# Rework of the first-layer-times-adapter product (G): computed transposed in two 512-column groups, turned back on the TensorEngine, with new semaphores and bank 6/7 scheduling

A Trainium2 kernel in raw Bass, reviewed for correctness before it was run.

## The reference

~~~python
import numpy as np
import jax
import jax.numpy as jnp
def _softmax(x, axis=-1):
    return jax.nn.softmax(x, axis=axis)
def _gelu(x):
    return jax.nn.gelu(x, approximate=True)
def _silu(x):
    return jax.nn.silu(x)
def _sigmoid(x):
    return jax.nn.sigmoid(x)
def _layernorm(x, axis=-1, eps=1e-05):
    m = jnp.mean(x, axis=axis, keepdims=True)
    v = jnp.var(x, axis=axis, keepdims=True)
    return (x - m) / jnp.sqrt(v + eps)
def _scatter_add(tgt, idx, src, axis=0):
    return tgt.at[idx].add(src)
def _segment_sum(src, seg, n):
    return jax.ops.segment_sum(src, seg, n)
kernel_name = 'mk_cond_resid_d2_seqx_r4_6747dd'
def setup_inputs(seed: int=0):
    np.random.seed(seed)
    _w = jnp.asarray
    def _rec_inputs():
        import jax
        import jax.numpy as jnp
        _rk = jax.random.key(seed)
        x = -0.000125 + 0.9999 * jax.random.normal(jax.random.fold_in(_rk, 1), (8, 256, 1024), jnp.float32)
        _lenS = 256 - jax.random.randint(jax.random.fold_in(_rk, 7), (8,), 0, max(1, 256 // 4) + 1, jnp.int32)
        _lenS2 = 256 - jax.random.randint(jax.random.fold_in(_rk, 8), (8,), 0, max(1, 256 // 4) + 1, jnp.int32)
        itok_B_0_23 = jax.random.randint(jax.random.fold_in(_rk, 11), (8,), 0, 24, jnp.int32)
        itok_B_6_15 = jax.random.randint(jax.random.fold_in(_rk, 12), (8,), 6, 16, jnp.int32)
        return (x, itok_B_0_23, itok_B_6_15)
    x, itok_B_0_23, itok_B_6_15 = _rec_inputs()
    def _L0_cond_setup():
        import jax, jax.numpy as jnp
        import numpy as np
        R = 16
        ALPHA = 32
        SCALING = ALPHA / R
        SLOTS = 32
        IN_F = 1024
        OUT_F = 1024
        B, T = (8, 256)
        key = jax.random.key(seed)
        k1, k2, k3, k4, k5, k6 = jax.random.split(key, 6)
        x = jax.random.normal(k1, (B, T, IN_F), dtype=jnp.float32)
        adapter_mapping = jax.random.randint(k2, (B,), 0, SLOTS, dtype=jnp.int32)
        W = jax.random.normal(k3, (OUT_F, IN_F), dtype=jnp.float32) * 0.02
        b = jax.random.normal(k4, (OUT_F,), dtype=jnp.float32) * 0.02
        lora_As = jax.random.normal(k5, (SLOTS, IN_F, R), dtype=jnp.float32) * 0.02
        lora_Bs = jax.random.normal(k6, (SLOTS, R, OUT_F), dtype=jnp.float32) * 0.02
        return {'x': x, 'adapter_mapping': adapter_mapping, 'W': W, 'b': b, 'lora_As': lora_As, 'lora_Bs': lora_Bs}
    _L0_cond_all = _L0_cond_setup()
    _L0_cond_in = {k: v for k, v in _L0_cond_all.items() if k in ('W', 'b', 'lora_As', 'lora_Bs')}
    del _L0_cond_all
    def _L1_cond_setup():
        import jax, jax.numpy as jnp
        import numpy as np
        B, S, D_IN, D_OUT = (4, 512, 1024, 1024)
        RANK, MAX_LORAS = (16, 32)
        key = jax.random.key(seed)
        ks = jax.random.split(key, 6)
        x = jax.random.normal(ks[0], (B, S, D_IN), dtype=jnp.float32)
        adapter_ids = jax.random.randint(ks[1], (B,), 0, MAX_LORAS)
        base_weight = jax.random.normal(ks[2], (D_OUT, D_IN), dtype=jnp.float32) * D_IN ** (-0.5)
        base_bias = jax.random.normal(ks[3], (D_OUT,), dtype=jnp.float32) * 0.01
        lora_A_w = jax.random.normal(ks[4], (MAX_LORAS, RANK, D_IN), dtype=jnp.float32) * D_IN ** (-0.5)
        lora_B_w = jax.random.normal(ks[5], (MAX_LORAS, D_OUT, RANK), dtype=jnp.float32) * RANK ** (-0.5)
        return {'x': x, 'adapter_ids': adapter_ids, 'base_weight': base_weight, 'base_bias': base_bias, 'lora_A_w': lora_A_w, 'lora_B_w': lora_B_w}
    _L1_cond_all = _L1_cond_setup()
    _L1_cond_in = {k: v for k, v in _L1_cond_all.items() if k in ('base_weight', 'base_bias', 'lora_A_w', 'lora_B_w')}
    del _L1_cond_all
    return {'x': x, 'itok_B_0_23': itok_B_0_23, 'itok_B_6_15': itok_B_6_15, 'L0_cond_W': _L0_cond_in['W'], 'L0_cond_b': _L0_cond_in['b'], 'L0_cond_lora_As': _L0_cond_in['lora_As'], 'L0_cond_lora_Bs': _L0_cond_in['lora_Bs'], 'L1_cond_base_weight': _L1_cond_in['base_weight'], 'L1_cond_base_bias': _L1_cond_in['base_bias'], 'L1_cond_lora_A_w': _L1_cond_in['lora_A_w'], 'L1_cond_lora_B_w': _L1_cond_in['lora_B_w']}
def reference(x, itok_B_0_23, itok_B_6_15, L0_cond_W, L0_cond_b, L0_cond_lora_As, L0_cond_lora_Bs, L1_cond_base_weight, L1_cond_base_bias, L1_cond_lora_A_w, L1_cond_lora_B_w):
    import jax
    import jax.numpy as jnp
    def _L0_cond_ref(x, adapter_mapping, W, b, lora_As, lora_Bs):
        import jax, jax.numpy as jnp
        import numpy as np
        R = 16
        ALPHA = 32
        SCALING = ALPHA / R
        SLOTS = 32
        IN_F = 1024
        OUT_F = 1024
        B, T = (8, 256)
        base_out = jnp.einsum('bti,oi->bto', x, W) + b
        A = lora_As[adapter_mapping]
        Bm = lora_Bs[adapter_mapping]
        lora_h = jnp.einsum('bti,bir->btr', x, A)
        lora_out = jnp.einsum('btr,bro->bto', lora_h, Bm)
        return base_out + lora_out * SCALING
    def _L1_cond_ref(x, adapter_ids, base_weight, base_bias, lora_A_w, lora_B_w):
        import jax, jax.numpy as jnp
        import numpy as np
        B, S, D_IN, D_OUT = (4, 512, 1024, 1024)
        RANK, MAX_LORAS = (16, 32)
        result = jnp.einsum('bsd,od->bso', x, base_weight) + base_bias
        A = lora_A_w[adapter_ids]
        Bw = lora_B_w[adapter_ids]
        h = jnp.einsum('bsd,brd->bsr', x, A)
        lora_out = jnp.einsum('bsr,bor->bso', h, Bw)
        result = result + lora_out
        return result.astype(x.dtype)
    x = x + _L0_cond_ref(x, itok_B_0_23, L0_cond_W, L0_cond_b, L0_cond_lora_As, L0_cond_lora_Bs)
    x = x + _L1_cond_ref(x, itok_B_6_15, L1_cond_base_weight, L1_cond_base_bias, L1_cond_lora_A_w, L1_cond_lora_B_w)
    return x
_drawn_inputs = setup_inputs
def setup_inputs(seed=0):
    import zlib
    import numpy as np
    out = dict(_drawn_inputs(seed))
    spreads = {}
    factors = {'L0_cond_b': 4.125, 'L1_cond_base_bias': 8.0}
    for name, (base, spread) in spreads.items():
        noise = np.random.default_rng([zlib.crc32(name.encode()), seed]).standard_normal(out[name].shape)
        drawn = base * np.exp(spread * noise) if base else spread * noise
        out[name] = jnp.asarray(drawn.astype(out[name].dtype))
    for name, factor in factors.items():
        out[name] = (out[name] * factor).astype(out[name].dtype)
    return out
~~~

## The kernel before

This version passed the check below.

~~~python
from contextlib import ExitStack
import concourse.bass as bass
from concourse import mybir
F32 = mybir.dt.float32
F32R = mybir.dt.float32r
I32 = mybir.dt.int32
ALU = mybir.AluOpType
ACT = mybir.ActivationFunctionType
P = 128
HALF = 512
STAGE_SLOTS = 3
BANKS_D = 6
FIRST_M = 3
DMA = 16
def lora_pair(nc, xT, W0, W1T, A0, B0T, A1T, B1, b0, b1, idx0, idx1, out):
    B, _, KT, T = xT.shape
    D = KT * P
    NH = D // HALF
    RK = A0.shape[-1]
    SLOTS = A0.shape[0]
    BR = B * RK
    assert BR == P and NH == 2 and T == 2 * P and B % 2 == 0
    QT = T // P
    STACK = 6 * RK + 2
    CHUNKS = [(0, D // 4), (D // 4, 5 * D // 8), (5 * D // 8, D)]
    NC = len(CHUNKS)
    AW = 4 * RK
    C0 = CHUNKS[0][1]
    W0_AT = 2 * AW
    AUX_ST = FIRST_M
    with ExitStack() as ctx:
        def sb(name, shape, dt):
            return ctx.enter_context(nc.sbuf_tensor(name, shape, dt))
        def sem(name):
            return ctx.enter_context(nc.semaphore(name))
        w0_hi = sb("w0_hi", [P, KT, W0_AT + D], F32R)
        w0_lo = sb("w0_lo", [P, KT, D], F32R)
        w1 = sb("w1", [P, 2 * KT * D], F32R)
        w1_hi = w1[:, 0:KT * D].rearrange("p (k n) -> p k n", k=KT)
        w1_lo = w1[:, KT * D:2 * KT * D].rearrange("p (k n) -> p k n", k=KT)
        stage = sb("stage", [P, STAGE_SLOTS, 2 * D], F32)
        a1 = sb("a1", [P, KT, 2 * BR], F32R)
        b0w = sb("b0w", [P, KT, 2 * BR + 2], F32R)
        g_all = sb("g_all", [P, KT, BR], F32)
        x_first = sb("x_first", [P, 2, KT * T], F32R)
        a0_raw = sb("a0_raw", [P, 2, KT * RK], F32)
        rows = sb("rows", [P, 2, D], F32)
        bias_sum, b1_raw = rows[:, 0, :], rows[:, 1, :]
        scratch = sb("scratch", [P, 2 * BR + 2], F32)
        s_t = sb("s_t", [P, BR], F32)
        t_diag = sb("t_diag", [P, P], F32)
        t_rows = sb("t_rows", [P, B, 2 * RK], F32)
        h_part = sb("h_part", [P, 2 * RK], F32)
        h_sum = sb("h_sum", [P, 2 * RK], F32)
        h_round = sb("h_round", [P, 2 * RK], F32R)
        h_rows = sb("h_rows", [P, 2, STACK], F32)
        ident = sb("ident", [P, P], F32)
        same_batch = sb("same_batch", [P, B, RK], F32)
        ones = sb("ones", [P, P], F32)
        b0_raw = sb("b0_raw", [P, KT], F32)
        t_sum = sb("t_sum", [P, 1], F32)
        r_dram = nc.dram_tensor("r_rows", (BR, 2, D), F32, kind="Internal").ap()
        b1_dram = nc.dram_tensor("b1_rows", (BR, 2, D), F32, kind="Internal").ap()
        idx = sb("idx", [1, 2 * B], I32)
        rb = w1[0:STACK, 0:B * D].rearrange("p (b n) -> p b n", b=B)
        at = B * D
        x_second = w1[:, at:at + 2 * KT * T].rearrange("p (s n) -> p s n", s=2)
        at += 2 * KT * T
        h_stack = [w1[0:STACK, at + q * P:at + (q + 1) * P] for q in range(2)]
        at += 2 * P
        c_hl = w1[0:B, at:at + 2 * D].rearrange("p (s n) -> p s n", s=2)
        at += 2 * D
        assert at <= 2 * KT * D
        x_hi = [v[:, 0, :].rearrange("p (k t) -> p k t", k=KT) for v in (x_first, x_second)]
        x_lo = [v[:, 1, :].rearrange("p (k t) -> p k t", k=KT) for v in (x_first, x_second)]
        r_hl = a1[:, :, :].rearrange("p k n -> p (k n)").rearrange("p (s n) -> p s n", s=2)
        b1_hl = b0w[:, :, :].rearrange("p k n -> p (k n)")[:, 0:2 * D].rearrange("p (s n) -> p s n", s=2)
        banks = [ctx.enter_context(nc.psum_tensor(f"bank{i}", [P, HALF], F32)) for i in range(8)]
        first_landed = [sem(f"first_landed{n}") for n in range(4)]
        w0_landed = [sem(f"w0_landed{s}") for s in range(STAGE_SLOTS)]
        w1_landed = [sem(f"w1_landed{s}") for s in range(STAGE_SLOTS)]
        lora_landed = sem("lora_landed")
        b1_landed = sem("b1_landed")
        idx_landed = sem("idx_landed")
        b0_landed = sem("b0_landed")
        bias1_landed = sem("bias1_landed")
        x_landed = [sem(f"x_landed{s}") for s in range(2)]
        a0_landed = [sem(f"a0_landed{s}") for s in range(2)]
        bounced = [sem("r_bounced"), sem("b1_bounced")]
        rb_landed = sem("rb_landed")
        stored = [sem(f"stored{s}") for s in range(2)]
        ident_made = sem("ident_made")
        masks_made = sem("masks_made")
        bias_zeroed = sem("bias_zeroed")
        diag_added = sem("diag_added")
        first_hi = sem("first_hi")
        first_lo = sem("first_lo")
        hi_made = sem("hi_made")
        lo_made = sem("lo_made")
        lora_hi = sem("lora_hi")
        lora_lo = sem("lora_lo")
        d_summed = sem("d_summed")
        d_hi = sem("d_hi")
        d_lo = sem("d_lo")
        aux_summed = sem("aux_summed")
        aux_copied = sem("aux_copied")
        aux_done = sem("aux_done")
        bias_step = sem("bias_step")
        st_step = sem("st_step")
        r_summed = sem("r_summed")
        c_summed = sem("c_summed")
        rc_hi = sem("rc_hi")
        b1_hi_made = sem("b1_hi_made")
        rc_lo = sem("rc_lo")
        ones_set = sem("ones_set")
        t_set = sem("t_set")
        t_summed = sem("t_summed")
        t_ready = sem("t_ready")
        aa_hi = sem("aa_hi")
        aa_ready = sem("aa_ready")
        x_hi_made = sem("x_hi_made")
        x_ready = sem("x_ready")
        h_summed = sem("h_summed")
        h_parted = sem("h_parted")
        h_added = sem("h_added")
        h_rounded = sem("h_rounded")
        h_rows_made = sem("h_rows_made")
        h_turned = sem("h_turned")
        h_ready = sem("h_ready")
        out_summed = sem("out_summed")
        out_copied = sem("out_copied")
        block = ctx.enter_context(nc.Block())
        LORA_AFTER = 6
        a1_raw = g_all[:, :, :].rearrange("p k n -> p (k n)")
        b0t_raw = b1_raw
        def slot_uses(k):
            return k // STAGE_SLOTS + (k % STAGE_SLOTS > 0)
        def w0_tile(part, m, k):
            at = W0_AT if part is w0_hi else 0
            return part[:, m, at + k * P:at + (k + 1) * P]
        def w0_row(part, k, m0, m1):
            at = W0_AT if part is w0_hi else 0
            return part[:, m0:m1, at + k * P:at + (k + 1) * P]
        def d_cols(part, m, lo, hi):
            at = 0 if part is w0_lo else AW if hi <= C0 else 2 * AW
            return part[:, m, at + lo:at + hi]
        CUT = D // 2
        def stage_w(k, which):
            return stage[:, k % STAGE_SLOTS, which * D:(which + 1) * D]
        def words(v):
            return v.bitcast(F32)
        @block.sync
        def _(sp):
            def load_x(s, b):
                sp.dma_start(stage[:, s, :], xT[bass.ds(b, 1), :, :, :].rearrange("b p k t -> p (b k t)")
                             ).then_inc(x_landed[s], DMA)
            for k in range(KT):
                s = k % STAGE_SLOTS
                if k >= STAGE_SLOTS:
                    sp.wait_ge(lo_made, 2 * (k - STAGE_SLOTS + 1))
                if k > 0:
                    sp.dma_start(stage_w(k, 0), W0[k * P:(k + 1) * P, :]).then_inc(w0_landed[s], DMA)
                    sp.dma_start(stage_w(k, 1), W1T[k * P:(k + 1) * P, :]).then_inc(w1_landed[s], DMA)
                else:
                    for n, (which, src, c) in enumerate(((0, W0, 0), (1, W1T, 0), (1, W1T, 1), (0, W0, 1))):
                        sp.dma_start(stage_w(0, which)[:, c * CUT:(c + 1) * CUT], src[0:P, c * CUT:(c + 1) * CUT]
                                     ).then_inc(first_landed[n], DMA)
                    sp.dma_start(idx[0:1, 0:B], idx0).then_inc(idx_landed, DMA)
                    sp.dma_start(idx[0:1, B:2 * B], idx1).then_inc(idx_landed, DMA)
                    sp.dma_start(b0_raw[:, :], b0).then_inc(b0_landed, DMA)
            sp.wait_ge(bias_zeroed, 1)
            sp.dma_start(bias_sum[0:1, :], b1).then_inc(bias1_landed, DMA)
            for s in range(2):
                last_tile = (KT - 1) // STAGE_SLOTS * STAGE_SLOTS + s
                sp.wait_ge(lo_made, 2 * (last_tile + 1))
                load_x(s, s)
            for n, (src, via) in enumerate(((r_hl, r_dram), (b1_hl, b1_dram))):
                sp.wait_ge(rc_lo, NH * (n + 1))
                sp.dma_start(via, words(src)).then_inc(bounced[n], DMA)
            sp.wait_ge(rc_lo, 3 * NH)
            for part in range(2):
                sp.dma_start(words(rb[6 * RK + part:6 * RK + part + 1, :, :]), words(c_hl[:, part, :])
                             ).then_inc(rb_landed, DMA)
            for n, via in enumerate((r_dram, b1_dram)):
                sp.wait_ge(bounced[n], DMA)
                for g, part in enumerate((0, 1, 0)):
                    r0 = (2 * g + n) * RK
                    sp.dma_start(words(rb[r0:r0 + RK, :, :]), via[:, part, :].rearrange("(b r) n -> r b n", b=B)
                                 ).then_inc(rb_landed, DMA)
            with sp.Fori(1, B // 2) as i:
                for s in range(2):
                    sp.wait_ge(x_ready, i * 2 + (s - 1))
                    load_x(s, i * 2 + s)
        RB_DMAS = 6 + 2
        @block.gpsimd
        def _(pool):
            nc.gpsimd.memset(ident[:, :], 0.0).then_inc(ident_made, 1)
            pool.wait_ge(ident_made, 1)
            nc.gpsimd.affine_select(out=ident[:, :], in_=ident[:, :], compare_op=ALU.not_equal, fill=1.0, base=0,
                                    pattern=[[-1, P]], channel_multiplier=1).then_inc(ident_made, 1)
            nc.gpsimd.memset(ones[:, :], 1.0)
            nc.gpsimd.memset(same_batch[:, :, :], 1.0).then_inc(masks_made, 1)
            pool.wait_ge(masks_made, 1)
            nc.gpsimd.affine_select(out=same_batch[:, :, :], in_=same_batch[:, :, :], compare_op=ALU.is_ge, fill=0.0,
                                    base=0, pattern=[[-RK, B], [0, RK]], channel_multiplier=1).then_inc(masks_made, 1)
            pool.wait_ge(masks_made, 2)
            nc.gpsimd.affine_select(out=same_batch[:, :, :], in_=same_batch[:, :, :], compare_op=ALU.is_ge, fill=0.0,
                                    base=RK - 1, pattern=[[RK, B], [0, RK]], channel_multiplier=-1
                                    ).then_inc(masks_made, 1)
            def adapter(b):
                return pool.value_load(idx[0:1, bass.ds(b, 1)], min_val=0, max_val=SLOTS - 1)
            pool.wait_ge(idx_landed, 2 * DMA)
            with pool.Fori(0, B) as b:
                i0, i1 = adapter(b), adapter(b + B)
                pool.dma_start(a1_raw[:, bass.ds(b * BR, BR)],
                               A1T[bass.ds(i1, 1), :, :, :].rearrange("s p k r -> p (s k r)")).then_inc(lora_landed, DMA)
                pool.dma_start(b0t_raw[:, bass.ds(b * BR, BR)],
                               B0T[bass.ds(i0, 1), :, :, :].rearrange("s p k r -> p (s k r)")).then_inc(lora_landed, DMA)
            def load_a0(s, b, free=None):
                i0 = adapter(b)
                if free is not None:
                    pool.wait_ge(aa_ready, free)
                pool.dma_start(a0_raw[:, s, :], A0[bass.ds(i0, 1), :, :, :].rearrange("s p k r -> p (s k r)")
                               ).then_inc(a0_landed[s], DMA)
            for s in range(2):
                load_a0(s, s)
            pool.wait_ge(lora_lo, 3)
            for b in range(B):
                i1 = adapter(B + b)
                pool.dma_start(b1_raw[b * RK:(b + 1) * RK, :],
                               B1[bass.ds(i1, 1), :, :].rearrange("s r n -> (s r) n")).then_inc(b1_landed, DMA)
            with pool.Fori(1, B // 2) as i:
                for s in range(2):
                    load_a0(s, i * 2 + s, i * 2 + (s - 1))
        D_PIECES = [(0, 0, C0), (0, C0, HALF)] + [(h, h * HALF, (h + 1) * HALF) for h in range(1, NH)]
        NP_D = len(D_PIECES)
        @block.scalar
        def _(act):
            def high_w(k):
                act.wait_ge(diag_added, 2 * k + 1)
                nc.scalar.copy(w0_row(w0_hi, k, 0, KT),
                               stage_w(k, 0).rearrange("p (m c) -> p m c", m=KT)).then_inc(hi_made, 1)
                act.wait_ge(diag_added, 2 * k + 2)
                nc.scalar.copy(w1_hi[:, k, :], stage_w(k, 1)).then_inc(hi_made, 1)
            def high_first():
                for n, (which, c) in enumerate(((0, 0), (1, 0), (1, 1), (0, 1))):
                    if n < 2:
                        act.wait_ge(diag_added, n + 1)
                    else:
                        act.wait_ge(first_landed[n], DMA)
                    if which == 0:
                        half = KT // 2
                        nc.scalar.copy(w0_row(w0_hi, 0, c * half, (c + 1) * half),
                                       stage_w(0, 0)[:, c * CUT:(c + 1) * CUT].rearrange("p (m c) -> p m c", m=half)
                                       ).then_inc(first_hi if n < 2 else hi_made, 1)
                    else:
                        nc.scalar.copy(w1_hi[:, 0, c * CUT:(c + 1) * CUT], stage_w(0, 1)[:, c * CUT:(c + 1) * CUT]
                                       ).then_inc(first_hi if n < 2 else hi_made, 1)
            def high_lora():
                act.wait_ge(lora_landed, 2 * B * DMA)
                for raw, to in ((a1_raw, a1), (b0t_raw, b0w)):
                    nc.scalar.copy(to[:, :, 0:BR].rearrange("p k (b r) -> p b k r", b=B),
                                   raw.rearrange("p (b k r) -> p b k r", b=B, k=KT)).then_inc(lora_hi, 1)
                act.wait_ge(b0_landed, DMA)
                nc.scalar.copy(b0w[:, :, 2 * BR], b0_raw[:, :]).then_inc(lora_hi, 1)
            def aux_copy(j):
                act.wait_ge(aux_summed, j + 1)
                if j >= 1:
                    act.wait_ge(aux_done, j)
                n = 2 * BR + 2 if j == AUX_ST else BR
                nc.scalar.copy(scratch[:, 0:n], banks[6 + j % 2][:, 0:n]).then_inc(aux_copied, 1)
            def high_d(m):
                if m >= FIRST_M:
                    act.wait_ge(d_summed, NH * (m - FIRST_M + 1))
                for h, lo, hi in D_PIECES:
                    nc.scalar.copy(d_cols(w0_hi, m, lo, hi), banks[(NH * m + h) % BANKS_D][:, lo - h * HALF:hi - h * HALF]
                                   ).then_inc(d_hi, 1)
            high_first()
            for k in range(KT):
                if k > 0:
                    high_w(k)
                if k == LORA_AFTER:
                    high_lora()
            for m in range(FIRST_M):
                aux_copy(m)
                high_d(m)
            aux_copy(AUX_ST)
            for m in range(FIRST_M, KT):
                aux_copy(m + 1)
                high_d(m)
            for h in range(NH):
                act.wait_ge(r_summed, h + 1)
                nc.scalar.mul(r_hl[:, 0, h * HALF:(h + 1) * HALF], banks[(NH * KT + h) % BANKS_D][:, :], 2.0
                              ).then_inc(rc_hi, 1)
            act.wait_ge(b1_landed, B * DMA)
            for h in range(NH):
                nc.scalar.copy(b1_hl[:, 0, h * HALF:(h + 1) * HALF], b1_raw[:, h * HALF:(h + 1) * HALF]
                               ).then_inc(rc_hi, 1)
            for h in range(NH):
                act.wait_ge(c_summed, h + 1)
                nc.scalar.copy(c_hl[:, 0, h * HALF:(h + 1) * HALF], banks[6 + h][0:B, :]).then_inc(rc_hi, 1)
            act.wait_ge(rc_lo, 3 * NH)
            def put(i, t, first):
                per = 2 * QT
                for c, (lo, hi) in enumerate(CHUNKS):
                    act.wait_ge(out_summed, (i * per + t) * NC + c + 1)
                    if c == 0 and (not first or t >= 2):
                        act.wait_ge(stored[t % 2], (i * (per // 2) + t // 2) * 2 * DMA)
                    at = AW if c == 0 and t // QT == 0 else 0
                    nc.scalar.copy(rows[:, t % 2, lo:hi], banks[NC * (t % 2) + c][:, at:at + hi - lo]
                                   ).then_inc(out_copied, 1)
                    if c > 0:
                        act.wait_ge(out_copied, (i * per + t) * NC + c + 1)
                        lo = 0 if c == 1 else lo
                        act.dma_start(out[bass.ds(i * (2 * T) + t * P, P), lo:hi], rows[:, t % 2, lo:hi]
                                      ).then_inc(stored[t % 2], DMA)
            for t in range(2 * QT):
                put(0, t, True)
            with act.Fori(1, B // 2) as i:
                for t in range(2 * QT):
                    put(i, t, False)
            for s in range(2):
                act.wait_ge(stored[s], B * QT // 2 * 2 * DMA)
        @block.vector
        def _(dve):
            def low_w(k):
                for which, landed in ((0, w0_landed), (1, w1_landed)):
                    dve.wait_ge(landed[k % STAGE_SLOTS], slot_uses(k) * DMA)
                    block_k = stage_w(k, which)[:, k * P:(k + 1) * P]
                    nc.vector.tensor_tensor(block_k, block_k, ident[:, :], ALU.add).then_inc(diag_added, 1)
                dve.wait_ge(hi_made, 2 * k + 1)
                nc.vector.tensor_tensor(w0_row(w0_lo, k, 0, KT), stage_w(k, 0).rearrange("p (m c) -> p m c", m=KT),
                                        w0_row(w0_hi, k, 0, KT), ALU.subtract).then_inc(lo_made, 1)
                dve.wait_ge(hi_made, 2 * k + 2)
                nc.vector.tensor_tensor(w1_lo[:, k, :], stage_w(k, 1), w1_hi[:, k, :], ALU.subtract
                                        ).then_inc(lo_made, 1)
            def low_first():
                dve.wait_ge(ident_made, 2)
                for which in range(2):
                    dve.wait_ge(first_landed[which], DMA)
                    block_0 = stage_w(0, which)[:, 0:P]
                    nc.vector.tensor_tensor(block_0, block_0, ident[:, :], ALU.add).then_inc(diag_added, 1)
                for n, (which, c) in enumerate(((0, 0), (1, 0), (1, 1), (0, 1))):
                    if n < 2:
                        dve.wait_ge(first_hi, n + 1)
                    else:
                        dve.wait_ge(hi_made, n - 1)
                    cols = slice(c * CUT, (c + 1) * CUT)
                    if which == 0:
                        half = KT // 2
                        m0, m1 = c * half, (c + 1) * half
                        nc.vector.tensor_tensor(w0_row(w0_lo, 0, m0, m1),
                                                stage_w(0, 0)[:, cols].rearrange("p (m c) -> p m c", m=half),
                                                w0_row(w0_hi, 0, m0, m1), ALU.subtract
                                                ).then_inc(first_lo if n < 2 else lo_made, 1)
                    else:
                        nc.vector.tensor_tensor(w1_lo[:, 0, cols], stage_w(0, 1)[:, cols], w1_hi[:, 0, cols],
                                                ALU.subtract).then_inc(first_lo if n < 2 else lo_made, 1)
            def low_lora():
                for n, (raw, to) in enumerate(((a1_raw, a1), (b0t_raw, b0w))):
                    dve.wait_ge(lora_hi, n + 1)
                    nc.vector.tensor_tensor(to[:, :, BR:2 * BR].rearrange("p k (b r) -> p b k r", b=B),
                                            raw.rearrange("p (b k r) -> p b k r", b=B, k=KT),
                                            to[:, :, 0:BR].rearrange("p k (b r) -> p b k r", b=B),
                                            ALU.subtract).then_inc(lora_lo, 1)
                dve.wait_ge(lora_hi, 3)
                nc.vector.tensor_tensor(b0w[:, :, 2 * BR + 1], b0_raw[:, :], b0w[:, :, 2 * BR],
                                        ALU.subtract).then_inc(lora_lo, 1)
            def g_add(m, j):
                dve.wait_ge(aux_copied, j + 1)
                nc.vector.tensor_tensor(g_all[:, m, :], banks[6 + j % 2][:, BR:2 * BR], scratch[:, 0:BR],
                                        ALU.add).then_inc(aux_done, 1)
            def low_d(m):
                for h, lo, hi in D_PIECES:
                    dve.wait_ge(d_hi, NP_D * m + sum(piece[0] <= h for piece in D_PIECES))
                    last = nc.vector.tensor_tensor(d_cols(w0_lo, m, lo, hi),
                                                   banks[(NH * m + h) % BANKS_D][:, lo - h * HALF:hi - h * HALF],
                                                   d_cols(w0_hi, m, lo, hi), ALU.subtract)
                    if hi == (h + 1) * HALF:
                        last.then_inc(d_lo, 1)
            def bias_add(k):
                for n, part in enumerate((w1_hi, w1_lo)):
                    if 2 * k + n == 0:
                        dve.wait_ge(bias1_landed, DMA)
                    else:
                        dve.wait_ge(bias_step, 2 * k + n)
                    nc.vector.scalar_tensor_tensor(out=bias_sum, in0=part[:, k, :], scalar=b0_raw[:, k:k + 1],
                                                   in1=bias_sum, op0=ALU.mult, op1=ALU.add).then_inc(bias_step, 1)
            def split_x(i, s, first=False):
                b = i * 2 + s
                dve.wait_ge(x_landed[s], (i + 1) * DMA)
                if not first:
                    dve.wait_ge(out_summed, (b - 1) * (QT * NC))
                raw = stage[:, s, :].rearrange("p (k t) -> p k t", k=KT)
                nc.vector.tensor_copy(x_hi[s], raw).then_inc(x_hi_made, 1)
                dve.wait_ge(x_hi_made, b + 1)
                nc.vector.tensor_tensor(x_lo[s], raw, x_hi[s], ALU.subtract).then_inc(x_ready, 1)
            def factors(i, s, first=False):
                b = i * 2 + s
                at_lo, at_hi = (0, AW // 2) if s == 0 else (AW + C0 + AW // 2, AW + C0)
                a_hi, a_lo = (w0_hi[:, :, at:at + 2 * RK] for at in (at_hi, at_lo))
                g = g_all[:, :, bass.ds(b * RK, RK)]
                a0 = a0_raw[:, s, :].rearrange("p (k r) -> p k r", k=KT)
                dve.wait_ge(a0_landed[s], (i + 1) * DMA)
                if not first:
                    dve.wait_ge(h_summed, (b - 1) * QT)
                nc.vector.tensor_copy(a_hi[:, :, 0:RK], a0).then_inc(aa_hi, 1)
                nc.vector.tensor_copy(a_hi[:, :, RK:2 * RK], g).then_inc(aa_hi, 1)
                dve.wait_ge(aa_hi, b * 2 + 2)
                nc.vector.tensor_tensor(a_lo[:, :, RK:2 * RK], g, a_hi[:, :, RK:2 * RK], ALU.subtract)
                nc.vector.tensor_tensor(a_lo[:, :, 0:RK], a0, a_hi[:, :, 0:RK], ALU.subtract).then_inc(aa_ready, 1)
            def stack_h(i, s, q):
                b = i * 2 + s
                n = b * QT + q + 1
                bank = banks[NC * q]
                at_lo, at_hi = (0, AW // 2) if s == 0 else (C0 + AW // 2, C0)
                dve.wait_ge(h_summed, n)
                nc.vector.tensor_tensor(h_part[:, :], bank[:, at_lo:at_lo + 2 * RK],
                                        t_rows[:, bass.ds(b, 1), :].rearrange("p b r -> p (b r)"), ALU.add
                                        ).then_inc(h_parted, 1)
                dve.wait_ge(h_parted, n)
                nc.vector.tensor_tensor(h_sum[:, :], bank[:, at_hi:at_hi + 2 * RK], h_part[:, :], ALU.add
                                        ).then_inc(h_added, 1)
                dve.wait_ge(h_added, n)
                nc.vector.tensor_copy(h_round[:, :], h_sum[:, :]).then_inc(h_rounded, 1)
                dve.wait_ge(h_rounded, n)
                for g in range(2):
                    nc.vector.tensor_copy(h_rows[:, q, g * 2 * RK:(g + 1) * 2 * RK], h_round[:, :])
                nc.vector.tensor_tensor(h_rows[:, q, 4 * RK:6 * RK], h_sum[:, :], h_round[:, :], ALU.subtract
                                        ).then_inc(h_rows_made, 1)
                dve.wait_ge(h_turned, n)
                nc.vector.tensor_copy(h_stack[q], banks[6 + q][0:STACK, 0:P]).then_inc(h_ready, 1)
            nc.vector.memset(bias_sum, 0.0).then_inc(bias_zeroed, 1)
            nc.vector.memset(h_rows[:, :, 6 * RK:STACK], 1.0).then_inc(ones_set, 1)
            nc.vector.memset(t_rows[:, :, :], 0.0).then_inc(t_set, 1)
            low_first()
            for k in range(KT):
                if k > 0:
                    low_w(k)
                if k == LORA_AFTER:
                    low_lora()
            for m in range(FIRST_M):
                g_add(m, m)
                low_d(m)
            dve.wait_ge(aux_copied, AUX_ST + 1)
            dve.wait_ge(masks_made, 3)
            nc.vector.tensor_tensor(s_t[:, :], scratch[:, 0:BR], scratch[:, BR:2 * BR], ALU.add).then_inc(st_step, 1)
            nc.vector.tensor_tensor(t_sum[:, :], scratch[:, 2 * BR:2 * BR + 1], scratch[:, 2 * BR + 1:2 * BR + 2],
                                    ALU.add).then_inc(aux_done, 1)
            dve.wait_ge(st_step, 1)
            nc.vector.tensor_tensor(s_t[:, :], s_t[:, :], same_batch[:, :, :].rearrange("p b r -> p (b r)"),
                                    ALU.mult).then_inc(st_step, 1)
            dve.wait_ge(aux_done, AUX_ST + 1)
            nc.vector.tensor_scalar(t_diag[:, :], ident[:, :], t_sum[:, 0:1], None, ALU.mult).then_inc(st_step, 1)
            for m in range(FIRST_M, KT):
                g_add(m, m + 1)
                if m < KT - 1:
                    for k in range(2 * (m - FIRST_M), 2 * (m - FIRST_M) + 2):
                        bias_add(k)
                else:
                    split_x(0, 0, True)
                    factors(0, 0, True)
                low_d(m)
            dve.wait_ge(t_set, 1)
            dve.wait_ge(t_summed, 1)
            nc.vector.tensor_copy(t_rows[:, :, RK:2 * RK], banks[0][:, 0:BR].rearrange("p (b r) -> p b r", b=B)
                                  ).then_inc(t_ready, 1)
            for h in range(NH):
                cols = slice(h * HALF, (h + 1) * HALF)
                dve.wait_ge(rc_hi, h + 1)
                nc.vector.scalar_tensor_tensor(out=r_hl[:, 1, cols], in0=banks[(NH * KT + h) % BANKS_D][:, :],
                                               scalar=2.0, in1=r_hl[:, 0, cols], op0=ALU.mult, op1=ALU.subtract
                                               ).then_inc(rc_lo, 1)
            for h in range(NH):
                cols = slice(h * HALF, (h + 1) * HALF)
                dve.wait_ge(rc_hi, NH + h + 1)
                nc.vector.tensor_tensor(b1_hl[:, 1, cols], b1_raw[:, cols], b1_hl[:, 0, cols], ALU.subtract
                                        ).then_inc(rc_lo, 1)
            for h in range(NH):
                cols = slice(h * HALF, (h + 1) * HALF)
                dve.wait_ge(rc_hi, 2 * NH + h + 1)
                nc.vector.tensor_tensor(c_hl[:, 1, cols], banks[6 + h][0:B, :], c_hl[:, 0, cols], ALU.subtract
                                        ).then_inc(rc_lo, 1)
            def rows_of_pair(i, first, last):
                stack_h(i, 0, 0)
                split_x(i, 1, first)
                factors(i, 1, first)
                stack_h(i, 0, 1)
                stack_h(i, 1, 0)
                if not last:
                    split_x(i + 1, 0)
                    factors(i + 1, 0)
                stack_h(i, 1, 1)
            dve.wait_ge(ones_set, 1)
            dve.wait_ge(t_ready, 1)
            rows_of_pair(0, True, False)
            with dve.Fori(1, B // 2 - 1) as i:
                rows_of_pair(i, False, False)
            rows_of_pair(B // 2 - 1, False, True)
        @block.tensor
        def _(pe):
            mm = nc.tensor.matmul
            def d_pass(m, h, k, left, right, start, stop):
                return mm(banks[(NH * m + h) % BANKS_D][:, :], w0_tile(left, m, k),
                          right[:, k, h * HALF:(h + 1) * HALF], start=start, stop=stop)
            def aux(j, m):
                if j >= 2:
                    pe.wait_ge(aux_done, j - 1)
                for k in range(KT):
                    for n, left in enumerate((w0_hi, w0_lo)):
                        last = mm(banks[6 + j % 2][:, 0:2 * BR], w0_tile(left, m, k), a1[:, k, :],
                                  start=(k == 0 and n == 0), stop=(k == KT - 1 and n == 1))
                last.then_inc(aux_summed, 1)
            for k in range(KT):
                for h in range(NH):
                    if k == 0 and h == 0:
                        pe.wait_ge(first_hi, 2)
                    else:
                        pe.wait_ge(hi_made, 2 * k + (2 if k else 1))
                    for m in range(FIRST_M):
                        d_pass(m, h, k, w0_hi, w1_hi, k == 0, False)
                for h in range(NH):
                    if k == 0 and h == 0:
                        pe.wait_ge(first_lo, 2)
                    else:
                        pe.wait_ge(lo_made, 2 * k + (2 if k else 1))
                    for m in range(FIRST_M):
                        d_pass(m, h, k, w0_hi, w1_lo, False, False)
                        d_pass(m, h, k, w0_lo, w1_hi, False, k == KT - 1)
            pe.wait_ge(lora_lo, 3)
            for m in range(FIRST_M):
                aux(m, m)
            pe.wait_ge(aux_done, AUX_ST - 1)
            for k in range(KT):
                for n in range(2):
                    last = mm(banks[6 + AUX_ST % 2][:, 0:2 * BR + 2], a1[:, k, n * BR:(n + 1) * BR], b0w[:, k, :],
                              start=(k == 0 and n == 0), stop=(k == KT - 1 and n == 1))
            last.then_inc(aux_summed, 1)
            for m in range(FIRST_M, KT):
                aux(m + 1, m)
                for h in range(NH):
                    pe.wait_ge(d_lo, NH * m + h + 1 - BANKS_D)
                    for k in range(KT):
                        d_pass(m, h, k, w0_hi, w1_hi, k == 0, False)
                        d_pass(m, h, k, w0_hi, w1_lo, False, False)
                        last = d_pass(m, h, k, w0_lo, w1_hi, False, k == KT - 1)
                    last.then_inc(d_summed, 1)
            pe.wait_ge(st_step, 3)
            pe.wait_ge(d_lo, NH * (KT - 1) + 1)
            mm(banks[0][:, 0:BR], ones[:, :], t_diag[:, :], start=True, stop=True).then_inc(t_summed, 1)
            pe.wait_ge(b1_landed, B * DMA)
            for h in range(NH):
                cols = slice(h * HALF, (h + 1) * HALF)
                bank = banks[(NH * KT + h) % BANKS_D]
                pe.wait_ge(d_lo, NH * KT + h + 1 - BANKS_D)
                mm(bank[:, :], s_t[:, :], b1_raw[:, cols], start=True, stop=False)
                for k in range(KT):
                    hi, lo = b0w[:, k, 0:BR], b0w[:, k, BR:2 * BR]
                    mm(bank[:, :], hi, w1_hi[:, k, cols], start=False, stop=False)
                    mm(bank[:, :], hi, w1_lo[:, k, cols], start=False, stop=False)
                    last = mm(bank[:, :], lo, w1_hi[:, k, cols], start=False, stop=(k == KT - 1))
                last.then_inc(r_summed, 1)
            pe.wait_ge(bias_step, 2 * KT)
            pe.wait_ge(aux_done, KT + 1)
            for h in range(NH):
                mm(banks[6 + h][0:B, :], ones[:, 0:B], bias_sum[:, h * HALF:(h + 1) * HALF], start=True, stop=True
                   ).then_inc(c_summed, 1)
            def chunk(s, q, c, ks):
                lo, hi = CHUNKS[c]
                bank = banks[NC * q + c]
                tok = slice(q * P, (q + 1) * P)
                if c > 0:
                    high = both = (2 * AW + lo, 2 * AW + hi)
                elif s == 0:
                    high, both = (0, AW + C0), (AW // 2, AW + C0)
                else:
                    high, both = (AW, 2 * AW + C0), (AW, AW + AW // 2 + C0)
                base = high[0]
                at = AW if c == 0 and s == 0 else 0
                for k in ks:
                    mm(bank[:, 0:high[1] - base], x_hi[s][:, k, tok], w0_hi[:, k, high[0]:high[1]],
                       start=(k == 0), stop=False)
                    mm(bank[:, at:at + hi - lo], x_hi[s][:, k, tok], w0_lo[:, k, lo:hi], start=False, stop=False)
                    last = mm(bank[:, both[0] - base:both[1] - base], x_lo[s][:, k, tok],
                              w0_hi[:, k, both[0]:both[1]], start=False, stop=(c == 0 and k == KT - 1))
                return last
            def rank_product(i, s, q, c):
                lo, hi = CHUNKS[c]
                at = AW if c == 0 and s == 0 else 0
                mm(banks[NC * q + c][:, at:at + hi - lo], h_stack[q],
                   w1[0:STACK, bass.ds((i * 2 + s) * D + lo, hi - lo)], start=False, stop=True,
                   skip_group_check=(c == 0)).then_inc(out_summed, 1)
            def token_tile(i, s, q, first):
                n = (i * 2 + s) * QT + q
                defer = first and s == 0
                if q == 0:
                    pe.wait_ge(x_ready, i * 2 + (s + 1))
                    pe.wait_ge(aa_ready, i * 2 + (s + 1))
                for c in range(NC):
                    if not defer:
                        pe.wait_ge(out_copied, n * NC + (c + 1 - 2 * NC))
                    if c < NC - 1:
                        last = chunk(s, q, c, range(KT))
                    if c == 0:
                        last.then_inc(h_summed, 1)
                pe.wait_ge(h_rows_made, n + 1)
                nc.tensor.transpose(banks[6 + q][0:STACK, 0:P], h_rows[:, q, :], ident[:, :]).then_inc(h_turned, 1)
                chunk(s, q, NC - 1, range(KT // 2))
                if not defer:
                    pe.wait_ge(h_ready, n + 1)
                    for c in range(NC - 1):
                        rank_product(i, s, q, c)
                chunk(s, q, NC - 1, range(KT // 2, KT))
                if not defer:
                    rank_product(i, s, q, NC - 1)
            pe.wait_ge(d_lo, NH * KT)
            pe.wait_ge(t_ready, 1)
            token_tile(0, 0, 0, True)
            pe.wait_ge(rc_lo, NH)
            token_tile(0, 0, 1, True)
            pe.wait_ge(rb_landed, RB_DMAS * DMA)
            for q in range(QT):
                pe.wait_ge(h_ready, q + 1)
                for c in range(NC):
                    rank_product(0, 0, q, c)
            for q in range(QT):
                token_tile(0, 1, q, True)
            with pe.Fori(1, B // 2) as i:
                for s in range(2):
                    for q in range(QT):
                        token_tile(i, s, q, False)
def kernel(x, itok_B_0_23, itok_B_6_15, L0_cond_W, L0_cond_b, L0_cond_lora_As, L0_cond_lora_Bs,
           L1_cond_base_weight, L1_cond_base_bias, L1_cond_lora_A_w, L1_cond_lora_B_w):
    import numpy as np
    import concourse.bacc as bacc
    from concourse.bass_utils import run_bass_kernel_spmd
    x = np.asarray(x)
    B, T, D = x.shape
    kt = D // P
    def by_partition(a, axis):
        a = np.asarray(a)
        a = np.moveaxis(a, axis, 1)
        a = a.reshape(a.shape[0], kt, P, *a.shape[2:])
        return np.moveaxis(a, 2, 1)
    ins = {
        "xT": by_partition(x, 2),
        "W0": np.asarray(L0_cond_W),
        "W1T": np.asarray(L1_cond_base_weight).T,
        "A0": by_partition(L0_cond_lora_As, 1),
        "B0T": by_partition(L0_cond_lora_Bs, 2),
        "A1T": by_partition(L1_cond_lora_A_w, 2),
        "B1": np.asarray(L1_cond_lora_B_w).transpose(0, 2, 1),
        "b0": np.asarray(L0_cond_b).reshape(kt, P).T,
        "b1": np.asarray(L1_cond_base_bias).reshape(1, D),
        "idx0": np.asarray(itok_B_0_23).reshape(1, B),
        "idx1": np.asarray(itok_B_6_15).reshape(1, B),
    }
    nc = bacc.Bacc("TRN2", target_bir_lowering=False, num_devices=1)
    arrays, args = {}, []
    for name, a in ins.items():
        a = np.ascontiguousarray(a)
        arrays[name] = a
        args.append(nc.dram_tensor(name, a.shape, mybir.dt.from_np(a.dtype), kind="ExternalInput").ap())
    out = nc.dram_tensor("out", (B * T, D), F32, kind="ExternalOutput").ap()
    lora_pair(nc, *args, out)
    r = run_bass_kernel_spmd(nc, [arrays], core_ids=[0])
    return r.results[0]["out"].reshape(B, T, D)
~~~

## The change

The old code built G one 128-row block at a time, with eight 256-column matmul groups interleaved with the D rows and a copy and an add for each. The new code computes G transposed, with the adapter factors as the stationary operand and four blocks of W0 streaming at once, so two accumulation groups of 512 columns replace the eight. The two halves go through a free staging slot, are transposed on the TensorEngine and are stored into `g_all` in two copies. New semaphores (`gt_*`, `g_ready`, `st_*`) replace the `aux_*` chain, and the wait ahead of the `t_diag` matmul is loosened to the last real user of bank 0.

~~~diff
--- before.py
+++ after.py
@@ -26,9 +26,10 @@
     NC = len(CHUNKS)
     AW = 4 * RK
     C0 = CHUNKS[0][1]
     W0_AT = 2 * AW
-    AUX_ST = FIRST_M
+    MH = KT // NH
+    assert FIRST_M <= MH
     with ExitStack() as ctx:
         def sb(name, shape, dt):
             return ctx.enter_context(nc.sbuf_tensor(name, shape, dt))
         def sem(name):
@@ -101,11 +102,14 @@
         lora_lo = sem("lora_lo")
         d_summed = sem("d_summed")
         d_hi = sem("d_hi")
         d_lo = sem("d_lo")
-        aux_summed = sem("aux_summed")
-        aux_copied = sem("aux_copied")
-        aux_done = sem("aux_done")
+        gt_summed = sem("gt_summed")
+        gt_copied = sem("gt_copied")
+        gt_turned = sem("gt_turned")
+        g_ready = sem("g_ready")
+        st_summed = sem("st_summed")
+        st_copied = sem("st_copied")
         bias_step = sem("bias_step")
         st_step = sem("st_step")
         r_summed = sem("r_summed")
         c_summed = sem("c_summed")
@@ -132,8 +136,10 @@
         block = ctx.enter_context(nc.Block())
         LORA_AFTER = 6
         a1_raw = g_all[:, :, :].rearrange("p k n -> p (k n)")
         b0t_raw = b1_raw
+        g_t = stage[:, STAGE_SLOTS - 1, 0:D]
+        G_T_AFTER = KT // STAGE_SLOTS * STAGE_SLOTS - 1
         def slot_uses(k):
             return k // STAGE_SLOTS + (k % STAGE_SLOTS > 0)
         def w0_tile(part, m, k):
             at = W0_AT if part is w0_hi else 0
@@ -262,14 +268,13 @@
                     nc.scalar.copy(to[:, :, 0:BR].rearrange("p k (b r) -> p b k r", b=B),
                                    raw.rearrange("p (b k r) -> p b k r", b=B, k=KT)).then_inc(lora_hi, 1)
                 act.wait_ge(b0_landed, DMA)
                 nc.scalar.copy(b0w[:, :, 2 * BR], b0_raw[:, :]).then_inc(lora_hi, 1)
-            def aux_copy(j):
-                act.wait_ge(aux_summed, j + 1)
-                if j >= 1:
-                    act.wait_ge(aux_done, j)
-                n = 2 * BR + 2 if j == AUX_ST else BR
-                nc.scalar.copy(scratch[:, 0:n], banks[6 + j % 2][:, 0:n]).then_inc(aux_copied, 1)
+            def copy_gt(g):
+                act.wait_ge(gt_summed, g + 1)
+                if g == 0:
+                    act.wait_ge(lo_made, 2 * (G_T_AFTER + 1))
+                nc.scalar.copy(g_t[:, g * HALF:(g + 1) * HALF], banks[6 + g][:, :]).then_inc(gt_copied, 1)
             def high_d(m):
                 if m >= FIRST_M:
                     act.wait_ge(d_summed, NH * (m - FIRST_M + 1))
                 for h, lo, hi in D_PIECES:
@@ -280,14 +285,16 @@
                 if k > 0:
                     high_w(k)
                 if k == LORA_AFTER:
                     high_lora()
-            for m in range(FIRST_M):
-                aux_copy(m)
+            copy_gt(0)
+            for m in range(FIRST_M - 1):
                 high_d(m)
-            aux_copy(AUX_ST)
+            copy_gt(1)
+            high_d(FIRST_M - 1)
+            act.wait_ge(st_summed, 1)
+            nc.scalar.copy(scratch[:, :], banks[6][:, 0:2 * BR + 2]).then_inc(st_copied, 1)
             for m in range(FIRST_M, KT):
-                aux_copy(m + 1)
                 high_d(m)
             for h in range(NH):
                 act.wait_ge(r_summed, h + 1)
                 nc.scalar.mul(r_hl[:, 0, h * HALF:(h + 1) * HALF], banks[(NH * KT + h) % BANKS_D][:, :], 2.0
@@ -365,12 +372,12 @@
                                             ALU.subtract).then_inc(lora_lo, 1)
                 dve.wait_ge(lora_hi, 3)
                 nc.vector.tensor_tensor(b0w[:, :, 2 * BR + 1], b0_raw[:, :], b0w[:, :, 2 * BR],
                                         ALU.subtract).then_inc(lora_lo, 1)
-            def g_add(m, j):
-                dve.wait_ge(aux_copied, j + 1)
-                nc.vector.tensor_tensor(g_all[:, m, :], banks[6 + j % 2][:, BR:2 * BR], scratch[:, 0:BR],
-                                        ALU.add).then_inc(aux_done, 1)
+            def store_g(g):
+                dve.wait_ge(gt_turned, g + 1)
+                nc.vector.tensor_copy(g_all[:, g * MH:(g + 1) * MH, :],
+                                      banks[7 - g][:, :].rearrange("p (m c) -> p m c", m=MH)).then_inc(g_ready, 1)
             def low_d(m):
                 for h, lo, hi in D_PIECES:
                     dve.wait_ge(d_hi, NP_D * m + sum(piece[0] <= h for piece in D_PIECES))
                     last = nc.vector.tensor_tensor(d_cols(w0_lo, m, lo, hi),
@@ -439,27 +446,28 @@
                     low_w(k)
                 if k == LORA_AFTER:
                     low_lora()
             for m in range(FIRST_M):
-                g_add(m, m)
                 low_d(m)
-            dve.wait_ge(aux_copied, AUX_ST + 1)
+            store_g(0)
+            dve.wait_ge(st_copied, 1)
             dve.wait_ge(masks_made, 3)
             nc.vector.tensor_tensor(s_t[:, :], scratch[:, 0:BR], scratch[:, BR:2 * BR], ALU.add).then_inc(st_step, 1)
             nc.vector.tensor_tensor(t_sum[:, :], scratch[:, 2 * BR:2 * BR + 1], scratch[:, 2 * BR + 1:2 * BR + 2],
-                                    ALU.add).then_inc(aux_done, 1)
+                                    ALU.add).then_inc(st_step, 1)
             dve.wait_ge(st_step, 1)
             nc.vector.tensor_tensor(s_t[:, :], s_t[:, :], same_batch[:, :, :].rearrange("p b r -> p (b r)"),
                                     ALU.mult).then_inc(st_step, 1)
-            dve.wait_ge(aux_done, AUX_ST + 1)
+            dve.wait_ge(st_step, 2)
             nc.vector.tensor_scalar(t_diag[:, :], ident[:, :], t_sum[:, 0:1], None, ALU.mult).then_inc(st_step, 1)
+            store_g(1)
             for m in range(FIRST_M, KT):
-                g_add(m, m + 1)
                 if m < KT - 1:
                     for k in range(2 * (m - FIRST_M), 2 * (m - FIRST_M) + 2):
                         bias_add(k)
                 else:
                     split_x(0, 0, True)
+                    dve.wait_ge(g_ready, NH)
                     factors(0, 0, True)
                 low_d(m)
             dve.wait_ge(t_set, 1)
             dve.wait_ge(t_summed, 1)
@@ -502,16 +510,21 @@
             mm = nc.tensor.matmul
             def d_pass(m, h, k, left, right, start, stop):
                 return mm(banks[(NH * m + h) % BANKS_D][:, :], w0_tile(left, m, k),
                           right[:, k, h * HALF:(h + 1) * HALF], start=start, stop=stop)
-            def aux(j, m):
-                if j >= 2:
-                    pe.wait_ge(aux_done, j - 1)
+            def turn_gt(g):
+                pe.wait_ge(gt_copied, NH if g == 0 else g + 1)
+                for m in range(MH):
+                    at = (g * MH + m) * P
+                    last = nc.tensor.transpose(banks[7 - g][:, m * P:(m + 1) * P], g_t[:, at:at + P], ident[:, :])
+                last.then_inc(gt_turned, 1)
+            def d_half(m, h):
+                pe.wait_ge(d_lo, NH * m + h + 1 - BANKS_D)
                 for k in range(KT):
-                    for n, left in enumerate((w0_hi, w0_lo)):
-                        last = mm(banks[6 + j % 2][:, 0:2 * BR], w0_tile(left, m, k), a1[:, k, :],
-                                  start=(k == 0 and n == 0), stop=(k == KT - 1 and n == 1))
-                last.then_inc(aux_summed, 1)
+                    d_pass(m, h, k, w0_hi, w1_hi, k == 0, False)
+                    d_pass(m, h, k, w0_hi, w1_lo, False, False)
+                    last = d_pass(m, h, k, w0_lo, w1_hi, False, k == KT - 1)
+                last.then_inc(d_summed, 1)
             for k in range(KT):
                 for h in range(NH):
                     if k == 0 and h == 0:
                         pe.wait_ge(first_hi, 2)
@@ -527,27 +540,33 @@
                     for m in range(FIRST_M):
                         d_pass(m, h, k, w0_hi, w1_lo, False, False)
                         d_pass(m, h, k, w0_lo, w1_hi, False, k == KT - 1)
             pe.wait_ge(lora_lo, 3)
-            for m in range(FIRST_M):
-                aux(m, m)
-            pe.wait_ge(aux_done, AUX_ST - 1)
+            for g in range(NH):
+                for k in range(KT):
+                    a1_hi, a1_lo = a1[:, k, 0:BR], a1[:, k, BR:2 * BR]
+                    p0_hi, p0_lo = (w0_row(part, k, g * MH, (g + 1) * MH) for part in (w0_hi, w0_lo))
+                    mm(banks[6 + g][:, :], a1_hi, p0_hi, start=(k == 0), stop=False)
+                    mm(banks[6 + g][:, :], a1_hi, p0_lo, start=False, stop=False)
+                    last = mm(banks[6 + g][:, :], a1_lo, p0_hi, start=False, stop=(k == KT - 1))
+                last.then_inc(gt_summed, 1)
+            pe.wait_ge(gt_copied, 1)
             for k in range(KT):
                 for n in range(2):
-                    last = mm(banks[6 + AUX_ST % 2][:, 0:2 * BR + 2], a1[:, k, n * BR:(n + 1) * BR], b0w[:, k, :],
+                    last = mm(banks[6][:, 0:2 * BR + 2], a1[:, k, n * BR:(n + 1) * BR], b0w[:, k, :],
                               start=(k == 0 and n == 0), stop=(k == KT - 1 and n == 1))
-            last.then_inc(aux_summed, 1)
-            for m in range(FIRST_M, KT):
-                aux(m + 1, m)
+            last.then_inc(st_summed, 1)
+            turn_gt(0)
+            d_half(FIRST_M, 0)
+            pe.wait_ge(st_copied, 1)
+            turn_gt(1)
+            for h in range(1, NH):
+                d_half(FIRST_M, h)
+            for m in range(FIRST_M + 1, KT):
                 for h in range(NH):
-                    pe.wait_ge(d_lo, NH * m + h + 1 - BANKS_D)
-                    for k in range(KT):
-                        d_pass(m, h, k, w0_hi, w1_hi, k == 0, False)
-                        d_pass(m, h, k, w0_hi, w1_lo, False, False)
-                        last = d_pass(m, h, k, w0_lo, w1_hi, False, k == KT - 1)
-                    last.then_inc(d_summed, 1)
-            pe.wait_ge(st_step, 3)
-            pe.wait_ge(d_lo, NH * (KT - 1) + 1)
+                    d_half(m, h)
+            pe.wait_ge(st_step, 4)
+            pe.wait_ge(d_lo, NH * (KT - 2) + 1)
             mm(banks[0][:, 0:BR], ones[:, :], t_diag[:, :], start=True, stop=True).then_inc(t_summed, 1)
             pe.wait_ge(b1_landed, B * DMA)
             for h in range(NH):
                 cols = slice(h * HALF, (h + 1) * HALF)
@@ -560,9 +579,9 @@
                     mm(bank[:, :], hi, w1_lo[:, k, cols], start=False, stop=False)
                     last = mm(bank[:, :], lo, w1_hi[:, k, cols], start=False, stop=(k == KT - 1))
                 last.then_inc(r_summed, 1)
             pe.wait_ge(bias_step, 2 * KT)
-            pe.wait_ge(aux_done, KT + 1)
+            pe.wait_ge(g_ready, NH)
             for h in range(NH):
                 mm(banks[6 + h][0:B, :], ones[:, 0:B], bias_sum[:, h * HALF:(h + 1) * HALF], start=True, stop=True
                    ).then_inc(c_summed, 1)
             def chunk(s, q, c, ks):
~~~

## The check

The check is the build for the chip, then a run in the instruction-level simulator with its race detector on. The run must end, and the outputs must be finite and agree with the reference within bounds. The ways it can end:

A. it passes
B. a data race: two accesses to the same memory (SBUF, PSUM or DRAM) that nothing orders, a PSUM bank conflict among them
C. a semaphore race: a wait that different increments can meet, or an increment or clear that is not ordered with a wait and can change what the wait sees
D. deadlock or hang: instructions wait on each other for ever, whether the build finds the cycle, the simulator stops, or the run times out
E. NaN or inf turns up in an output or on the way
F. wrong values: finite, but they differ from the reference by more than the check allows
G. a read of memory that was never written or still holds another tile's data, or an access out of bounds
H. the build refuses the kernel: no space, an operand or instruction that the hardware rules do not allow, or a check of the builder such as low-precision accumulation
I. the chip stops the program with an error

## The review, before the run

Sizes used: KT=8, NH=2, MH=4, BR=128, FIRST_M=3, BANKS_D=6.

**W0 overwritten in place (highest risk).** `high_d(m)` and `low_d(m)` overwrite row m of `w0_hi`/`w0_lo`, and the new G matmuls read rows 0..3 (g=0) and 4..7 (g=1).
- ACT runs `copy_gt(0)`, which waits `gt_summed` ≥ 1, before `high_d(0)` and `high_d(1)`. By then g=0 is complete, and g=1 touches only rows 4..7.
- `high_d(2)` follows `copy_gt(1)`. Rows 3 and up wait on `d_summed`, which comes after both groups in PE order.
- `low_d` follows `d_hi`. Safe.

**Operands ready.** The main loop has waited for `hi_made` and `lo_made` ≥ 16, which covers all eight rows. That includes rows 4..7 of k=0, which raise `hi_made` rather than `first_hi`. `lora_lo` ≥ 3 covers `a1` and `b0w`.

**Banks 6 and 7.**
- Bank 6: G group 0, ACT copy, PE waits `gt_copied` ≥ 1, S/T product, ACT copy to `scratch`, PE waits `st_copied` ≥ 1, `turn_gt(1)`, `store_g(1)`.
- Bank 7: G group 1, ACT copy, `gt_copied` ≥ 2, `turn_gt(0)`, `store_g(0)`.
- The bias matmuls then wait `g_ready` ≥ 2, which covers both DVE reads. No two engines share a bank at once.
- Four transposes per bank leave each other's data intact. The Trainium skill's PSUM page says the start flag clears bits, not data, and names packed transposes as fine.

**`g_t` in the stage.** Slot 2 is last used by k=5, and G_T_AFTER = 8//3*3−1 = 5. The wait is `lo_made` ≥ 12, and `lo_made` rises by two per k. The x loads use slots 0 and 1 only.

**`g_all` aliases `a1_raw`.** `store_g` runs after `gt_turned`, hence after `lora_lo`, hence after both engines have read the raw factors. `factors(0, 0, True)` waits `g_ready` ≥ 2.

**Loosened wait.** Bank 0 serves D indices 0, 6 and 12. Index 12 is (m=6, h=0), and `d_lo` ≥ NH*(KT−2)+1 = 13 is exactly its completion. Rows for m=7 use banks 2 and 3.

**`st_step`.**
- It now counts four: s_t add, t_sum, mask multiply, `t_diag`.
- The multiply waits 1, `t_diag` waits 2 and PE waits 4.
- All increments come from DVE in order, so each wait has one meaning.

**Deadlock trace.**
- PE needs `gt_copied` 1 and 2. ACT reaches both with no wait on later PE work, since `high_d(0..2)` has no `d_summed` wait.
- `d_half(3, 0)` needs `d_lo` ≥ 1, from `low_d(0)`.
- `st_copied` needs only `st_summed`.
- DVE's `store_g(1)` needs `gt_turned` 2, which PE reaches with `d_lo` ≥ 1 only.
- `high_d(3)` needs `d_summed` ≥ 2, after `d_half(3, 1)`. No cycle.

**Layout.**
- `a1_hi` as stationary gives partition (b r) and columns (m c).
- Each transposed 128-column block gives G[c, br] for block m, which is the `g_all[:, m, :]` that `factors` slices by `b * RK`.
- `banks[7 - g]` matches in `turn_gt` and `store_g`.

**`ident` for PE.** DVE waits `ident_made` ≥ 2 before its increments of `lo_made` and `lora_lo`, which PE has waited on. Ordered transitively.

**Numerics.** The lo·lo term of G is dropped, as D already does. The transpose is fp32 to fp32, as for `h_rows`.

**Unwritten reads.** Both banks are fully written before a 512-column read. `scratch` is 258 wide and the S/T product writes 258 columns.

**Least trusted place.** The G matmuls pass a three-dimensional moving operand, `w0_row(part, k, g * MH, (g + 1) * MH)` of [128, 4, 128], against a flat [128, 512] output. The counts agree at 512, one bank, and the inner run is contiguous. Only a builder rule on equal shapes could refuse it, and nothing shown states one.

Chances: A 0.86, B 0.03, C 0.01, D 0.02, E 0.01, F 0.02, G 0.01, H 0.04, I 0.00.

Forecast: A

## The result

The version passed the check.

## Why

The kernel was built and run once as a whole. No earlier attempt and no run with a part left out is shown, so the reasons below come from the code, and each slip is not run.

**W0 read and overwritten.** The new G matmuls read rows 0 to 3 of `w0_hi`/`w0_lo` for g=0 and rows 4 to 7 for g=1, and `high_d`/`low_d` write D into the same rows. ACT calls `copy_gt(0)`, with `act.wait_ge(gt_summed, g + 1)`, before `high_d(0)` and `high_d(1)`. Group 0 is then complete, and group 1 does not touch those rows. `high_d(2)` comes after `copy_gt(1)`. From row 3 on, `act.wait_ge(d_summed, NH * (m - FIRST_M + 1))` asks for both halves of row m, which PE issues after both G groups. If `high_d(0)` stood ahead of `copy_gt(0)`, ACT could replace row 0 while group 0 still streamed it.

**Banks 6 and 7.** `turn_gt(0)` writes bank 7, which holds group 1, so its wait is `NH if g == 0 else g + 1`, that is 2. With 1, the transposes could have entered bank 7 while ACT was copying it. Bank 6 passes from group 0 to the S/T product behind `pe.wait_ge(gt_copied, 1)`, then to `turn_gt(1)` behind `pe.wait_ge(st_copied, 1)`. The bias matmuls reuse both banks after `pe.wait_ge(g_ready, NH)`, where `g_ready` is raised by the DVE copies that empty them.

**No cycle.** In DVE order the three `low_d` calls come first, then `store_g(0)`, the S/T work and `store_g(1)`. In PE order `turn_gt(0)` comes first, then `d_half(FIRST_M, 0)`, then `turn_gt(1)`. That half waits for `d_lo` ≥ 6 + 0 + 1 − 6 = 1, which `low_d(0)` gives before DVE reaches `store_g`. Had `store_g(1)` stood ahead of `low_d(0)`, DVE would wait for a `turn_gt(1)` that PE reaches only after that `d_lo`, and both would stop.

**The loosened wait.** Counting the 512-column halves of D as `NH * m + h`, bank 0 serves halves 0, 6 and 12. `pe.wait_ge(d_lo, NH * (KT - 2) + 1)` is 13, the count reached when DVE has finished half 12. A wait of 12 could leave that half open while the `t_diag` product overwrote the bank.

**`st_step`.** DVE raises it four times in order: the S sum, `t_sum`, the mask product and `t_diag`. The waits for 1, 2 and 4 therefore name one step each. PE's old value of 3 would now be met before `t_diag` is complete.

**`g_t` and `g_all`.** Staging slot 2 last holds k=5, and ACT waits for `lo_made` ≥ 12; later x loads use slots 0 and 1. PE had already waited for `lo_made` ≥ 16 before the G groups, so this wait appears redundant. `factors(0, 0, True)` follows `dve.wait_ge(g_ready, NH)`.

**Layout and numbers.** Group g leaves partitions (b r) and columns (m c). Each 128-column transpose gives the block for `g_all[:, m, :]`, and `7 - g` names the same bank in `turn_gt` and `store_g`. The old sum held all four hi/lo products; the new one drops lo·lo, and the outputs still agreed. The margin of that agreement is not shown, nor is the change in run time.

## On a chip

The pass is from the simulator; no run on a chip is shown. The Trainium skill's PSUM page says a bank collision on the chip raises an error and can return wrong data, so the handovers of banks 6 and 7 rest there on the same semaphores. Whether the float32r matmuls and fp32 transposes give the same last bits on silicon is settled by nothing shown.

## The review in hindsight

The forecast of a pass was right. The steps that decided it were the ownership chains for banks 6 and 7, the row split between G group 0 and group 1 set against `high_d`, and the count of 13 for `d_lo` with bank 0's D indices 0, 6 and 12 named.

The place trusted least was the three-dimensional moving operand against a flat 512-column output. The build accepted it, so that doubt is closed for this builder.

One line is short: "`store_g(1)` needs `gt_turned` 2, which PE reaches with `d_lo` ≥ 1 only". PE also passes `pe.wait_ge(st_copied, 1)` on the way. The review covers that wait one bullet earlier, so the conclusion stands. Its numerics line says that D already drops lo·lo, which is correct, but does not say that the old G sum kept that term, so this is a small change in the arithmetic of G.

## What to carry to other kernels

When a few wide accumulation groups replace many narrow ones, list each operand row with all its readers and check that an in-place overwrite waits for every one of them. Write each PSUM bank's owners in order and name the semaphore at every handover; the Trainium skill's PSUM page asks for guards by bank and quadrant, not by address. When a wait value is loosened, work out which piece last used that bank and what count its release reaches. When a shared counter gains a step, recount every wait on it.
